# A change to a kernel

A Trainium2 kernel in raw Bass. Each change is traced through the code before it is run; then its result is given, and at the end why.

## The inputs

From the reference program:

~~~python
kernel_name = 'mk_hybrid_d1_jaxref_r8_1fccc2'
~~~

The reference program's inputs, by name, type and shape:

~~~text
L0_attn_a_x: float32 [8, 512, 128]
L0_attn_a_W_qkv: float32 [128, 3072]
L0_attn_a_RF: float32 [16, 64, 64]
L0_attn_a_W_out: float32 [1024, 128]
L0_attn_a_b_out: float32 [128]
L0_attn_b_w_qkvb: float32 [3088, 128]
L0_attn_b_w_o: float32 [128, 1024]
L0_attn_b_ln_g: float32 [128]
L0_attn_b_ln_b: float32 [128]
L0_ffn_Wr: float32 [128, 8]
L0_ffn_W1: float32 [8, 128, 512]
L0_ffn_W2: float32 [8, 512, 128]
~~~

## The kernel

This version passes the check below. Parts that the changes do not touch are left out, as marked.

~~~python
from contextlib import ExitStack
import concourse.bass as bass
from concourse import mybir
F32 = mybir.dt.float32
U32 = mybir.dt.uint32
ALU = mybir.AluOpType
ACT = mybir.ActivationFunctionType
AX_X = mybir.AxisListType.X
P = 128
BATCH, SEQ, DIM = 8, 512, 128
NT = SEQ // P
HEADS, DH = 16, 64
PAIRS = HEADS // 2
HD = HEADS * DH
STAB = 1e-6
LN_EPS = 1e-5
EPS = 1e-5
EXPERTS, FF = 8, 512
FC = FF // P
TOKENS = BATCH * SEQ
SLOTS, HID_SLOTS, W1_SLOTS, W1_AHEAD = 20, 4, 6, 4
BLOCKS = 2 * TOKENS // P + EXPERTS - 1
REGION = TOKENS + P
UNUSED = EXPERTS * REGION
ROW = DIM + 2
NOWHERE = 2 * TOKENS
A_FULL, A_TAILS = 40, 31
B_FULL, B_TAILS = (24, 40), 32
T = BATCH
NG = SEQ // P
TOK = P * T
BL = P // T
NTAU = P // BL
SCALE = float(DH) ** -0.5
EXPS = 3
class Kernel:
    def __init__(self, nc, ctx):
        self.nc, self.ctx = nc, ctx
        self.passed = self.sem("passed")
    def sem(self, name):
        return self.ctx.enter_context(self.nc.semaphore(name))
    def sb(self, ctx, name, shape, dt=F32):
        return ctx.enter_context(self.nc.sbuf_tensor(name, shape, dt))
    def pb(self, ctx, name, shape=(P, 512), dt=F32):
        return ctx.enter_context(self.nc.psum_tensor(name, list(shape), dt))
def wait_apart(eng, sem, value, passed):
    eng.wait_ge(sem, value)
    eng.sem_inc(passed, 1)
# ... lines 49 to 70 left out
    def root(self, pool, minus_half, k, first=0, last=None):
        last = self.n if last is None else last
        pool.wait_ge(self.var_ready, k + 1)
        pool.tensor_tensor(self.rstd[:, first:last], self.var_eps[:, first:last], minus_half[:, first:last], ALU.pow)\
            .then_inc(self.rstd_ready, 1)
# ... lines 76 to 80 left out
class Router:
    STEPS = 16
    def __init__(self, K, C, ctx, tag, bank, tiles, ids, rows, more_slots=()):
        self.C, self.bank, self.tiles, self.ids, self.rows = C, bank, tiles, ids, rows
# ... lines 85 to 96 left out
        self.before = K.sb(ctx, f"{tag}_before", [P, NT, EXPERTS])
# ... lines 98 to 114 left out
    def use(self, slot, earlier):
        self.slot, self.earlier = slot, earlier
        self.sent, self.place_id = self.sents[slot], self.place_ids[:, slot, :, :]
# ... lines 118 to 121 left out
    def then(self, dve, ins, r, step):
        ins.then_inc(self.route_step, 1)
        dve.wait_ge(self.route_step, r * self.STEPS + step)
    def statistics(self, dve, r):
        self.ln.statistics(dve, self.tiles(r), r)
# ... lines 127 to 195 left out
    def turned(self, act, r):
        act.wait_ge(self.xnT_done, r + 1)
        act.copy(self.xnT[:, :], self.bank[:, :]).then_inc(self.xnT_ready, 1)
    def exponent(self, act, r):
        act.wait_ge(self.gap_ready, r + 1)
        act.activation(self.ratio[:, :], self.gap[:, :], ACT.Exp).then_inc(self.ratio_ready, 1)
    def root(self, pool, r):
        self.ln.root(pool, self.C["minus_half"], r)
    def send_one(self, pool, r, i):
        if i == 0:
            wait_apart(pool, self.place_ready, r + 2, self.ln.passed)
        n, k = i // 2, i % 2
        pool.indirect_dma_start(self.rows, bass.IndirectOffsetOnAxis(self.place_id[:, k, n:n + 1], 0),
                                self.sent[:, n, k, :], None).then_inc(self.sent_done[self.slot], 16)
    def send(self, pool, r):
        for i in range(2 * NT):
            self.send_one(pool, r, i)
    def sent_all(self, sp, uses):
        for sem, n in zip(self.sent_done, uses):
            wait_apart(sp, sem, n * 2 * NT * 16, self.ln.passed)
class BlockTable:
    PARTS = 4
    def __init__(self, K, C, tag, rows, scratch, bounds):
        self.C, self.rows, self.scratch, self.bounds = C, rows, scratch, bounds
# ... lines 220 to 232 left out
    def area(self, a, b):
        o, self.offset = self.offset, self.offset + a * b
        return self.scratch[:, o:self.offset].rearrange("p (a b) -> p a b", a=a)
    def store_unused(self, sp):
        sp.dma_start(self.rows[UNUSED:UNUSED + P, :], self.C["filler"][:, :]).then_inc(self.filler_stored, 16)
# ... lines 238 to 242 left out
    def tails_stored(self, sp):
        sp.wait_ge(self.filler_stored, 16 * (EXPERTS + 1))
    def then(self, dve, ins):
        self.steps += 1
        ins.then_inc(self.table_step, 1)
        dve.wait_ge(self.table_step, self.steps)
    def make(self, dve, phase):
        for i in range(self.PARTS):
            self.part(dve, phase, i)
# ... lines 252 to 276 left out
        rows, ends = self.n_blocks.unsqueeze(1).to_broadcast([P, EXPERTS + 1, EXPERTS]), self.ends
# ... lines 278 to 290 left out
    def starts(self, dve, phase, lo, hi, last, regions):
# ... lines 292 to 305 left out
        if not last:
# ... lines 307 to 311 left out
            else:
                self.then(dve, dve.tensor_tensor(self.used, taken, self.capped[:, 0:EXPERTS], ALU.subtract))
def load_experts(eng, C, inp, w_in):
    for e in range(EXPERTS):
        eng.dma_start(C["w1"][:, e, :], inp["W1"][e]).then_inc(w_in, 16)
        eng.dma_start(C["w2"][:, e, :, :], inp["W2"][e].rearrange("(a p) c -> p a c", p=P)).then_inc(w_in, 16)
def store_less_last(dve, rows, done, last):
    n = rows.shape[1]
# ... lines 320 to 323 left out
class AttentionWeights:
    FILLS = 14
    def __init__(self, K, C, A, early, later, widest, banks):
        self.C, self.A, self.banks = C, A, banks
# ... lines 328 to 339 left out
    def reads(self, n):
        return n // 2 + 1
    def wait_read(self, pe, n):
        pe.wait_ge(self.bank_read[n % 2], self.reads(n))
    def all_read(self, pe):
        for n in (len(self.fills) - 2, len(self.fills) - 1):
            self.wait_read(pe, n)
    def load_qkv(self, sp, inp):
        for sem, lo, hi in ((0, HD, 2 * HD), (1, 0, HD), (1, 2 * HD, 3 * HD)):
            sp.dma_start(self.w_qkv[:, lo:hi], inp["W_qkv"][:, lo:hi]).then_inc(self.w_in[sem], 16)
    def load_blocks(self, act, inp):
        act.wait_ge(self.ident_step, 2)
        for hh in range(2):
            rows = slice(hh * DH, (hh + 1) * DH)
            act.dma_start(self.rf_blk[rows, :, hh, :], inp["RF"].rearrange("(p e) d r -> e d p r", e=2)[hh]).then_inc(self.blk_in, 16)
            act.dma_start(self.wout_blk[rows, :, hh, :],
                          inp["W_out"].rearrange("(p e d) c -> e d p c", e=2, d=DH)[hh]).then_inc(self.blk_in, 16)
    def constants(self, pool):
        C, step = self.C, self.ident_step
# ... lines 359 to 371 left out
        C, A, step = self.C, self.A, self.ident_step
# ... lines 373 to 383 left out
    RANKS, CONSTANTS = 8, 13
    def masks(self, dve):
        C = self.C
# ... lines 387 to 400 left out
    MASKS = 6
    def tables(self, dve):
        C = self.C
# ... lines 404 to 460 left out
class MemoryWeights:
    FILLS = 9
    def __init__(self, K, C):
        self.C = C
# ... lines 465 to 467 left out
    @staticmethod
    def load(sp, C, inp):
        qkvb = inp["w_qkvb"].rearrange("(p e r) c -> e r p c", e=2, r=3 * DH + 1)
        for kind in range(3):
            for hh in range(2):
                sp.dma_start(C["b_rows"][hh * DH:(hh + 1) * DH, kind * PAIRS:(kind + 1) * PAIRS, :],
                             qkvb[hh, kind * DH:(kind + 1) * DH]).then_inc(C["brows_in"], 16)
        sp.dma_start(C["beta_rows"][:, 0, :], inp["w_qkvb"].rearrange("(h r) c -> h r c", h=HEADS)[:, 3 * DH, :])\
            .then_inc(C["brows_in"], 16)
        sp.dma_start(C["wo_rows"][:, :], inp["w_o"]).then_inc(C["brows_in"], 16)
    @staticmethod
    def less_last(dve, C):
        dve.wait_ge(C["brows_in"], 128)
        for i in range(6):
            store_less_last(dve, C["b_rows"][:, 4 * i:4 * i + 4, :], (C["brows_less"], 2 * i), 1.0 if i < 4 else 0.0)
        store_less_last(dve, C["beta_rows"][:, :, :], (C["brows_less"], 12), 0.0)
    def turn(self, pe, banks):
        C, ident = self.C, self.C["ident"]
        for n in range(self.FILLS):
            b = banks[n % len(banks)]
            if n >= len(banks):
                pe.wait_ge(self.bank_read, self.read0 + n - len(banks) + 1)
            if n < 6:
                for j in range(4):
                    ins = pe.transpose(b[:, j * P:(j + 1) * P], C["b_rows"][:, 4 * n + j, :], ident[:, :])
            elif n == 6:
                ins = pe.transpose(b[:, 0:HEADS], C["beta_rows"][:, 0, :], ident[0:HEADS, 0:HEADS])
            else:
                for j in range(4):
                    q = 4 * (n - 7) + j
                    ins = pe.transpose(b[:, j * P:(j + 1) * P], C["wo_rows"][:, q * P:(q + 1) * P], ident[:, :])
            ins.then_inc(self.bank_full, 1)
    def read(self, act, banks):
        C = self.C
        for n in range(self.FILLS):
            b = banks[n % len(banks)]
            act.wait_ge(self.bank_full, self.full0 + n + 1)
            if n < 6:
                dst, o = (C["b_qkT"], n) if n < 4 else (C["b_vT"], n - 4)
                ins = act.copy(dst[:, o * 512:o * 512 + 512], b[:, :])
            elif n == 6:
                ins = act.copy(C["b_betaT"][:, 0:HEADS], b[:, 0:HEADS])
            else:
                ins = act.copy(C["b_oT"][:, 4 * (n - 7):4 * (n - 7) + 4, :], b[:, :].rearrange("p (a c) -> p a c", a=4))
            ins.then_inc(self.bank_read, 1)
def linear_attention(K, C, A, inp, normd, rows, parts):
    nc = K.nc
    x = C["x"]
    with ExitStack() as ctx:
        xn = [K.sb(ctx, f"a_xn{i}", [P, NT, DIM]) for i in range(2)]
        xnT = [K.sb(ctx, f"a_xnT{i}", [P, SEQ]) for i in range(2)]
        phik = K.sb(ctx, "phik", [P, NT, HD])
        phiqT = [K.sb(ctx, f"phiqT{i}", [P, PAIRS, SEQ]) for i in range(2)]
        rn_wide = K.sb(ctx, "a_rn_wide", [P, PAIRS, SEQ])
        kxT = K.sb(ctx, "kxT", [P, HD])
        kv = [K.sb(ctx, f"kv{i}", [P, PAIRS, DIM + 1]) for i in range(2)]
        ksum_blk = K.sb(ctx, "ksum_blk", [P, PAIRS, 32])
        norm = K.sb(ctx, "a_norm", [P, P])
        rnorm = K.sb(ctx, "a_rnorm", [P, P])
        ln = LayerNorm(K, ctx, "a_ln", NT)
        ring = [K.pb(ctx, f"a_ring{i}") for i in range(2)]
        wide_bank = [K.pb(ctx, f"a_wide{i}") for i in range(4)]
        y_bank = K.pb(ctx, "a_y")
        t_bank = K.pb(ctx, "a_t")
        x_in = [K.sem(f"x_in{i}") for i in range(3)]
        rn_stored = K.sem("a_rn_stored")
        rn_loaded = [K.sem(f"a_rn_loaded{i}") for i in range(2)]
        xn_ready = K.sem("a_xn_ready")
        ring_full = K.sem("a_ring_full")
        ring_read = K.sem("a_ring_read")
        kx_done = K.sem("a_kx_done")
        kxT_ready = K.sem("a_kxT_ready")
        kv_done = K.sem("a_kv_done")
        kv_ready = K.sem("a_kv_ready")
        ksum_ready = K.sem("a_ksum_ready")
        norm_done = K.sem("a_norm_done")
        norm_step = K.sem("a_norm_step")
        rnorm_ready = K.sem("a_rnorm_ready")
        spread_done = K.sem("a_spread_done")
        phiq_scaled = K.sem("a_phiq_scaled")
        bias_added = K.sem("a_bias_added")
        y_done = K.sem("a_y_done")
        y_added = K.sem("a_y_added")
        FEATURES, SLOTS = 16, 17
        def y_of(t):
            return ring[0] if t == BATCH - 2 else y_bank
        KV_PARTS = ((0, 3, 2), (3, 6, 3), (6, 8, 0))
        DATA = DIM - 1
        def feature_slot(t, k):
            return SLOTS * t + 1 + k
        def tiles(t):
            return [x[:, t * NT + n, :] for n in range(NT)]
        def x_of(t):
            return x[:, t * NT:(t + 1) * NT, :]
        def data_tiles(t):
            return [x[:, t * NT + n, 0:DATA] for n in range(NT)]
        def over_batches(body):
            for t in range(BATCH):
                body(t, t % 2)
        def has_next(t, ahead):
            return t + ahead < BATCH
        router = Router(K, C, ctx, "f_route", t_bank, tiles, lambda t: C["part_ids"][:, t * NT:(t + 1) * NT, :],
                        rows)
        LAST = BATCH - 1
        F = ExpertLayer.FLOATS
        phik_flat = phik[:, :, :].rearrange("p n c -> p (n c)")
        phiq_flat = phiqT[LAST % 2 - 1][:, :, :].rearrange("p a n -> p (a n)")
        rn_flat = rn_wide[:, :, :].rearrange("p a n -> p (a n)")
        o, W = F["w1_now"] + F["blkT"], F["hidT"]
        wide_y = (phiq_flat.shape[1] - W) // DIM
        homes = {"w1_now": phik_flat[:, 0:F["w1_now"]], "blkT": phik_flat[:, F["w1_now"]:o], "hidT": phiq_flat[:, 0:W],
                 "blk": [rn_flat[:, u * ROW:(u + 1) * ROW] for u in range(ExpertLayer.BLOCK_SLOTS)],
                 "y": [phiq_flat[:, W + u * DIM:W + (u + 1) * DIM] for u in range(wide_y)]
                 + [phik_flat[:, o + u * DIM:o + (u + 1) * DIM] for u in range(ExpertLayer.BLOCK_SLOTS - wide_y)]}
        block_table = BlockTable(K, C, "f", rows, rn_flat[:, ExpertLayer.BLOCK_SLOTS * ROW:][:, 0:1280], ((0, A_FULL), (A_FULL, BLOCKS)))
        ffn = ExpertLayer(K, C, ctx, "f", 0, rows, parts, homes, wide_bank[0:2], ring, wide_bank[2:4])
        later = phiqT[1][:, :, :].rearrange("p a n -> p (a n)")
        weights = AttentionWeights(K, C, A, phik_flat, later, rn_flat, wide_bank + [y_bank, t_bank])
        block = ctx.enter_context(nc.Block())
        def route_slot(r):
            router.use(r % 2, r // 2)
        @block.sync
        def _(sp):
            def spread_norm(t):
                wait_apart(sp, rnorm_ready, t + 1, K.passed)
                for half in range(2 if t > 0 else 0):
                    wait_apart(sp, rn_loaded[half], 32 * t, K.passed)
                for j in range(4):
                    sp.dma_start(normd[:, j * P:(j + 1) * P], rnorm[32 * j:32 * j + HEADS, :]).then_inc(rn_stored, 16)
                wait_apart(sp, rn_stored, 64 * (t + 1), K.passed)
                if t > 0:
                    sp.wait_ge(phiq_scaled, 8 * t)
                for half in range(2):
                    for hh in range(2):
                        sp.dma_start(rn_wide[hh * DH:(hh + 1) * DH, 4 * half:4 * half + 4, :],
                                     normd.rearrange("(p e) s -> e p s", e=2)[hh, 4 * half:4 * half + 4].partition_broadcast(DH))\
                            .then_inc(rn_loaded[half], 16)
            weights.load_qkv(sp, inp)
            for t in range(BATCH):
                sp.dma_start(x_of(t), inp["x"][t].rearrange("(p g) c -> p g c", p=P)).then_inc(x_in[min(t, 2)], 16)
                if t == 1:
                    sp.dma_start(C["b_out"][:, :], inp["b_out"].partition_broadcast(P)).then_inc(x_in[2], 16)
                    sp.dma_start(C["w_r"][:, :], inp["Wr"]).then_inc(x_in[2], 16)
                    wait_apart(sp, weights.blk_in, 64, K.passed)
            sp.dma_start(C["ln_g"][:, :], inp["ln_g"].partition_broadcast(P)).then_inc(x_in[2], 16)
            sp.dma_start(C["ln_b"][:, :], inp["ln_b"].partition_broadcast(P)).then_inc(x_in[2], 16)
            MemoryWeights.load(sp, C, inp)
            sp.wait_ge(weights.masks_ready, 5)
            block_table.store_unused(sp)
            load_experts(sp, C, inp, C["w_in"][0])
            for t in range(LAST):
                spread_norm(t)
            wait_apart(sp, block_table.table_ready, 1, K.passed)
            wait_apart(sp, phiq_scaled, 8 * LAST, K.passed)
            router.sent_all(sp, (BATCH // 2 - 1, BATCH // 2 - 1))
            for j in range(BLOCKS):
                if 0 <= j - A_TAILS < EXPERTS:
                    block_table.store_tail(sp, j - A_TAILS)
                if j == A_FULL:
                    block_table.tails_stored(sp)
                    wait_apart(sp, block_table.table_ready, 2, K.passed)
                    router.sent_all(sp, (BATCH // 2, BATCH // 2))
                ffn.fetch(sp, j)
            load_first_part(sp, K, C, ffn, parts, 0)
        @block.tensor
        def _(pe):
            def transposes(t, par):
# ... lines 635 to 771 left out
            for j in range(BLOCKS):
# ... lines 773 to 780 left out
                elif j in (11, 13, 16):
                    route_slot(LAST)
                    (router.turn, router.score, router.rank)[(11, 13, 16).index(j)](pe, LAST)
        @block.scalar
        def _(act):
            def turned(t, par):
                act.wait_ge(ring_full, SLOTS * t + 1)
                act.copy(xnT[par][:, :], ring[par][:, :]).then_inc(ring_read, 1)
            def features(t, par, ks):
                for k in ks:
                    act.wait_ge(ring_full, feature_slot(t, k) + 1)
                    dst = phik[:, k // 2, (k % 2) * 512:(k % 2) * 512 + 512] if k < 8 else phiqT[par][:, k - 8, :]
                    act.activation(dst, ring[(par + 1 + k) % 2][:, :], ACT.Relu).then_inc(ring_read, 1)
            def body(t, par):
                more = has_next(t, 1)
                if t > 1:
                    route_slot(t - 2)
                    router.exponent(act, t - 2)
                for half in range(2):
                    act.wait_ge(kx_done, 2 * t + half + 1)
                    act.copy(kxT[:, half * 512:half * 512 + 512], wide_bank[half][:, :]).then_inc(kxT_ready, 1)
                if more:
                    features(t + 1, 1 - par, range(0, 2))
                for i, (a, b, bank) in enumerate(KV_PARTS):
                    act.wait_ge(kv_done, 3 * t + i + 1)
                    act.copy(kv[par][:, a:b, :], wide_bank[bank][:, 0:(b - a) * (DIM + 1)].rearrange("p (a c) -> p a c", a=b - a))\
                        .then_inc(kv_ready, 1)
                if more:
                    features(t + 1, 1 - par, range(2, 11))
                    if t > 0:
                        route_slot(t - 1)
                        router.turned(act, t - 1)
                    features(t + 1, 1 - par, range(11, FEATURES))
                if has_next(t, 2):
                    turned(t + 2, par)
            weights.load_blocks(act, inp)
            for n in range(1, len(weights.fills), 2):
                weights.read(act, act.copy, n)
            turned(0, 0)
            features(0, 0, range(FEATURES))
            turned(1, 1)
            over_batches(body)
            ffn.turned(act, 0)
            ffn.turned(act, 1)
            ffn.relu(act, 0)
            for j in range(BLOCKS):
                if j + 2 < BLOCKS:
                    ffn.turned(act, j + 2)
                if j + 1 < BLOCKS:
                    ffn.relu(act, j + 1)
                ffn.weigh(act, j)
                if j == 3:
                    router.turned(act, LAST - 1)
                elif j == 7:
                    router.exponent(act, LAST - 1)
                elif j == 11:
                    router.turned(act, LAST)
                elif j == 15:
                    router.exponent(act, LAST)
            load_first_part(act, K, C, ffn, parts, 1)
        def pace(t, i):
            if i == 1:
# ... lines 843 to 845 left out
            return y_done, NT * (t - 1) + min(i - 2, NT)
        @block.gpsimd
        def _(pool):
            def body(t, par):
                if has_next(t, 2):
                    ln.root(pool, C["minus_half"], t + 2)
                if t > 1:
                    route_slot(t - 2)
                for i in range(2 * NT if t > 1 else 0):
                    if i and t < LAST:
                        sem, count = pace(t, i)
                        wait_apart(pool, sem, count, K.passed)
                    router.send_one(pool, t - 2, i)
                if 0 < t < LAST:
                    route_slot(t - 1)
                    router.root(pool, t - 1)
            weights.constants(pool)
            pool.wait_ge(weights.masks_ready, 4)
            ln.root(pool, C["minus_half"], 0)
            ln.root(pool, C["minus_half"], 1)
            weights.later_constants(pool)
            over_batches(body)
            router.root(pool, LAST - 1)
            for j in range(BLOCKS):
                ffn.scatter(pool, j)
                if j == 1:
                    router.root(pool, LAST)
                elif j == 10:
                    route_slot(LAST - 1)
                    router.send(pool, LAST - 1)
                elif j == 16:
                    route_slot(LAST)
                    router.send(pool, LAST)
        @block.vector
        def _(dve):
            def normalize(t, par):
# ... lines 882 to 998 left out
class ExpertLayer:
    BLOCK_SLOTS = SLOTS
    FLOATS = {"blkT": HID_SLOTS * P, "hidT": HID_SLOTS * FC * P, "w1_now": W1_SLOTS * FF}
    def __init__(self, K, C, ctx, tag, n_use, rows, parts, homes, t_bank, hid_bank, y_bank):
        self.K, self.C, self.rows, self.parts = K, C, rows, parts
        self.first, self.n_use = n_use * BLOCKS, n_use
        self.w_in = C["w_in"][n_use]
# ... lines 1006 to 1012 left out
    def taker(self, j):
        return "w1_copied" if self.shared and j % 2 else "w1_ready"
    def takes(self, j):
        return (0 if self.taker(j) == "w1_copied" else self.first) + sum(self.taker(i) == self.taker(j) for i in range(j + 1))
    def slot(self, j):
        return self.first + j, j % SLOTS
    def of_pair(self, q, rounds):
        whole = sum(j % SLOTS // 2 == q for j in range(BLOCKS))
        return 16 * (self.n_use * whole + min(2 * rounds, whole))
# ... lines 1022 to 1027 left out
    def stored(self, sp):
        for q in range(SLOTS // 2):
            sp.wait_ge(self.F["y_stored"][q], self.of_pair(q, BLOCKS))
    def scatter(self, pool, j):
        b, u = self.slot(j)
        wait_apart(pool, self.F["y_ready"], b + 1, self.K.passed)
        pool.indirect_dma_start(self.parts, bass.IndirectOffsetOnAxis(self.blk[u][:, DIM + 1:ROW].bitcast(U32), 0),
                                self.y[u], None, bounds_check=2 * TOKENS - 1, oob_is_err=False)\
            .then_inc(self.F["y_stored"][u // 2], 16)
    def weights_loaded(self, pe):
        pe.wait_ge(self.w_in, 32 * EXPERTS)
# ... lines 1039 to 1074 left out
    def take(self, copy, eng, j):
        b = self.first + j
        e = eng.value_load(self.C["table"][0:1, 1, j:j + 1], min_val=0, max_val=EXPERTS - 1)
        if b >= W1_SLOTS:
            eng.wait_ge(self.F["hid_done"], b - W1_SLOTS + 1)
        copy(self.w1_now[:, b % W1_SLOTS, :], self.C["w1"][:, bass.ds(e, 1), :].rearrange("p a f -> p (a f)"))\
            .then_inc(self.F[self.taker(j)], 1)
    def weigh(self, eng, j):
        b, u = self.slot(j)
        eng.wait_ge(self.F["y_done"], b + 1)
        eng.activation(self.y[u], self.y_bank[j % 2][:, 0:P], ACT.Copy, scale=self.blk[u][:, DIM:DIM + 1])\
            .then_inc(self.F["y_ready"], 1)
def load_first_part(eng, K, C, ffn, parts, k):
    ffn.stored(eng)
    wait_apart(eng, ffn.F["w1_ready"], ffn.takes(BLOCKS - 1), K.passed)
    group = parts.rearrange("(k t p g) c -> k g p t c", k=2, t=T, p=P)[k, 0]
    for half, sem in enumerate((C["first_half"], C["part_in"][0])):
        t = slice(half * T // 2, (half + 1) * T // 2)
        eng.dma_start(C["first_part"][:, k, t, :], group[:, t, :]).then_inc(sem, 16)
class FinalSum:
    SLOTS = 4
    def __init__(self, K, C, part, parts, out, part_in):
        self.x, self.part, self.parts, self.out, self.part_in = C["x"], part, parts, out, part_in
        self.sum_step, self.x_stored = K.sem("sum_step"), K.sem("x_stored")
    def x_of(self, t):
        return self.x[:, t * NT:(t + 1) * NT, :]
    def load(self, sp):
        for t in range(BATCH):
            if t >= self.SLOTS:
                sp.wait_ge(self.sum_step, 2 * (t - self.SLOTS) + 2)
            for k in range(2):
                sp.dma_start(self.part[:, t % self.SLOTS, k, :, :],
                             self.parts.rearrange("(k t p g) c -> k t p g c", k=2, t=BATCH, p=P)[k, t])\
                    .then_inc(self.part_in[t % self.SLOTS], 16)
    def store(self, act):
        for t in range(BATCH):
            act.wait_ge(self.sum_step, 2 * t + 2)
            act.dma_start(self.out[t].rearrange("(p g) c -> p g c", p=P), self.x_of(t)).then_inc(self.x_stored, 16)
        act.wait_ge(self.x_stored, 16 * BATCH)
    def add(self, dve):
        for t in range(BATCH):
            dve.wait_ge(self.part_in[t % self.SLOTS], 32 * (t // self.SLOTS + 2))
            for k in range(2):
                if k:
                    dve.wait_ge(self.sum_step, 2 * t + 1)
                dve.tensor_tensor(self.x_of(t), self.x_of(t), self.part[:, t % self.SLOTS, k, :, :], ALU.add)\
                    .then_inc(self.sum_step, 1)
def delta_memory(K, C, cd, gd, inp, rows, parts, out):
    nc = K.nc
    x = C["x"]
    QH = HEADS // 4
    with ExitStack() as ctx:
        h = K.sb(ctx, "b_h", [P, 2, T, DIM])
        hT = K.sb(ctx, "b_hT", [P, 2, TOK])
        exps = K.sb(ctx, "b_exp", [P, EXPS, 512])
        kq = K.sb(ctx, "b_kq", [P, 2, 2, TOK])
        gram = C["wide"][:, :].rearrange("p (a b k h) -> p a b k h", a=NTAU, b=32, k=2)
        outT = K.sb(ctx, "b_outT", [P, 2, T, 2, DH])
        res = outT[:, 0, :, :, :].rearrange("p t j c -> p t (j c)")
        v = K.sb(ctx, "b_v", [P, NTAU, HD])
        spread_flat = C["early"][:, :]
        part_homes = [None, v[:, 0:2, :].rearrange("p k (t c) -> p k t c", t=T)] \
            + [spread_flat[:, i * 2 * HD:(i + 1) * 2 * HD].rearrange("p (k t c) -> p k t c", k=2, t=T) for i in range(2)]
        coef = K.sb(ctx, "b_coef", [P, T, T, 2, HEADS])
        sums = K.sb(ctx, "b_sums", [P, 2, T, 2, HEADS])
        rsum = K.sb(ctx, "b_rsum", [P, T, 2, HEADS])
        den = K.sb(ctx, "b_den", [P, T, 2, HEADS])
        rden = K.sb(ctx, "b_rden", [P, T, 2, HEADS])
        beta = K.sb(ctx, "b_beta", [P, T, HEADS])
        gamma = K.sb(ctx, "b_gamma", [P, T, HEADS])
        key_scale = K.sb(ctx, "b_key_scale", [P, T, HEADS])
        out_scale = K.sb(ctx, "b_out_scale", [P, T, HEADS])
        prod = K.sb(ctx, "b_prod", [P, T, T, HEADS])
        mix = K.sb(ctx, "b_mix", [P, T, T, HEADS])
        mix_tok = K.sb(ctx, "b_mix_tok", [P, NTAU, T, HEADS])
        spread = C["early"][:, :].rearrange("p (i h a t b) -> p i h a t b", i=2, h=QH, a=NTAU, t=T)
        own = K.sb(ctx, "b_own", [P, T])
        own_wide = K.sb(ctx, "b_own_wide", [P, 2, T])
        sums_raw = prod[:, 0:4, :, :].rearrange("p a t h -> p (a t h)").rearrange("p (a t b) -> p a t b", a=2, t=T)
        ln = LayerNorm(K, ctx, "b_ln", T)
        ln_out = LayerNorm(K, ctx, "b_ln_out", T)
        ring = [K.pb(ctx, f"b_ring{i}") for i in range(4)]
        g_bank = [K.pb(ctx, f"b_g{i}") for i in range(2)]
        s_bank = K.pb(ctx, "b_s")
        r_bank = K.pb(ctx, "b_r")
        names = ["h_ready", "hT_full", "hT_ready", "v_full", "v_ready", "kq_full", "exp_ready", "kq_ready",
                 "gram_done", "gram_read0", "gram_read1", "sums_read", "beta_logit", "beta_exp", "solve_step",
                 "gram_stored0", "gram_stored1", "coef_loaded", "mix_ready", "mix_stored", "tok_loaded", "own_step", "spread_built", "late_built",
                 "mixed_full", "outT_ready", "att_done", "att_read", "normed", "scaled", "shifted", "x_ready", "parts_added"]
        S = {n: K.sem(f"b_{n}") for n in names}
        part_in = C["part_in"]
        def x_tile(g, t):
            return x[:, g + t * NG, :]
        def x_group(g):
            return x[:, 0:BATCH * NT, :].rearrange("p (t g) c -> p g t c", g=NG)[:, g, :, :]
        def routed_ids(m, j):
            return C["part_ids"][:, :, :].rearrange("p (t g) k -> p g t k", g=NG)[:, m, 4 * j:4 * j + 4, :]
        def quarter(tokens, j):
            return tokens.rearrange("c (e a f n) -> c e f a n", e=2, f=2, n=BL // 2 * T)[:, j % 2, j // 2, :, :]
        kq_flat = kq[:, :, :, :].rearrange("p a b n -> p (a b n)")
        v_flat = v[:, :, :].rearrange("p a c -> p (a c)")
        F = ExpertLayer.FLOATS
        hT_flat = hT[:, :, :].rearrange("p a n -> p (a n)")
        homes, o = {}, 0
        for name in ("hidT", "blkT"):
            homes[name] = v_flat[:, o:o + F[name]]
            o += F[name]
        homes["y"] = [v_flat[:, o + u * DIM:o + (u + 1) * DIM] for u in range(SLOTS)]
        o += SLOTS * DIM
        SENT = NT * 2 * ROW
        late_sents = [v_flat[:, o + i * SENT:o + (i + 1) * SENT].rearrange("p (n k c) -> p n k c", n=NT, k=2) for i in range(2)]
        homes["w1_now"] = kq_flat[:, 0:F["w1_now"]]
        in_hT = 2 * TOK // ROW
        kq_rest = kq_flat[:, F["w1_now"]:F["w1_now"] + (SLOTS - in_hT) * ROW]
        homes["blk"] = [hT_flat[:, u * ROW:(u + 1) * ROW] for u in range(in_hT)] \
            + [kq_rest[:, u * ROW:(u + 1) * ROW] for u in range(SLOTS - in_hT)]
        late_res = h[:, 0, :, :]
        router = Router(K, C, ctx, "g_route", r_bank, None, None, rows, late_sents)
        ffn = ExpertLayer(K, C, ctx, "g", 1, rows, parts, homes, (s_bank, g_bank[0]), ring[0:2], ring[2:4])
        block_table = BlockTable(K, C, "g", rows, exps[:, :, :].rearrange("p a n -> p (a n)"),
                                 ((0, B_FULL[0]), B_FULL, (B_FULL[1], BLOCKS)))
        final = FinalSum(K, C, spread[:, :, :, :, :, :].rearrange("p i h a t b -> p (i h a t b)")
                         .rearrange("p (i k g c) -> p i k g c", i=FinalSum.SLOTS, k=2, g=NT), parts, out, part_in)
        weights = MemoryWeights(K, C)
        weight_banks = ring + g_bank
        def route(r):
            m, j = r // 2, r % 2
            router.use(*((r % 2, r // 2) if r < 6 else (r - 4, 0)))
            router.tiles = lambda _: [x_tile(m, 4 * j + n) for n in range(NT)]
            router.ids = lambda _: routed_ids(m, j)
            return r
        def routes_of_mixing(m):
            return (2 * m - 2, 2 * m - 1) if m in (1, 2) else (4,) if m == NG - 1 else None
        def res_of(m):
            return late_res if m == 2 else res
        def value_bank(k):
            return ring[k % 4 if k < 8 else (k + 2) % 4]
        block = ctx.enter_context(nc.Block())
        def scale_and_add(dve, m, i):
            if i == 0:
                dve.wait_ge(S["normed"], m + 1)
                dve.tensor_tensor(res_of(m), res_of(m), C["ln_g"][:, :].unsqueeze(1).to_broadcast([P, T, DIM]), ALU.mult)\
                    .then_inc(S["scaled"], 1)
            else:
                dve.wait_ge(S["scaled"], m + 1)
                dve.wait_ge(S["shifted"], m + 1)
                dve.tensor_tensor(x_group(m), x_group(m), res_of(m), ALU.add).then_inc(S["x_ready"], 1)
        def store_products(eng, g, first):
            wait_apart(eng, S["gram_read0"], (g + 1) * PAIRS, K.passed)
            wait_apart(eng, S["gram_read1"], (g + 1) * PAIRS, K.passed)
            if g > 0:
                wait_apart(eng, S["coef_loaded"], g * 16, K.passed)
            for b in range(first, BL, 2):
                eng.dma_start(gd.rearrange("(j a b) s n -> j b s a n", j=2, b=T)[b // T, b % T],
                              gram[b * T:(b + 1) * T, :, (b % 4) * T:(b % 4 + 1) * T, :, :]
                              .rearrange("p a t k h -> p a (t k h)")).then_inc(S[f"gram_stored{first}"], 16)
        @block.sync
        def _(sp):
            def load_coef(g):
                for i in range(2):
                    wait_apart(sp, S[f"gram_stored{i}"], (g + 1) * 8 * BL, K.passed)
                if g > 0:
                    sp.wait_ge(S["mix_ready"], g)
                sp.dma_start(coef[:, :, :, :, :].rearrange("p s t k h -> p (s t k h)"), gd.rearrange("b s n -> b (s n)"))\
                    .then_inc(S["coef_loaded"], 16)
            def store_mix(m):
                sp.wait_ge(S["mix_ready"], m + 1)
                if m > 0:
                    wait_apart(sp, S["tok_loaded"], m * 32, K.passed)
                sp.dma_start(cd.rearrange("b s n -> b (s n)"), mix[:, :, :, :].rearrange("p s t h -> p (s t h)"))\
                    .then_inc(S["mix_stored"], 16)
            def load_mix(m):
                wait_apart(sp, S["mix_stored"], (m + 1) * 16, K.passed)
                if m > 0:
                    sp.wait_ge(S["spread_built"], 2 * m)
                    sp.wait_ge(S["late_built"], 2 * m)
                for j in range(2):
                    sp.dma_start(mix_tok[j * DH:(j + 1) * DH, :, :, :].rearrange("p a t h -> p a (t h)"),
                                 cd.rearrange("(j a b) s n -> j (b s) a n", j=2, b=T)[j]).then_inc(S["tok_loaded"], 16)
            for g in range(1, NG):
                if g == 2:
                    wait_apart(sp, weights.bank_read, weights.read0 + weights.FILLS, K.passed)
                for k in range(2):
                    sp.dma_start(part_homes[g][:, k, :, :],
                                 parts.rearrange("(k t p g) c -> k g p t c", k=2, t=T, p=P)[k, g]).then_inc(part_in[g], 16)
            store_products(sp, 0, 0)
            load_coef(0)
            for g in range(1, NG):
                store_mix(g - 1)
                load_mix(g - 1)
                store_products(sp, g, 0)
                load_coef(g)
            load_experts(sp, C, inp, C["w_in"][1])
            store_mix(NG - 1)
            load_mix(NG - 1)
            block_table.store_unused(sp)
            wait_apart(sp, block_table.table_ready, 1, K.passed)
            wait_apart(sp, S["kq_ready"], 32 * NG, K.passed)
            wait_apart(sp, S["gram_done"], PAIRS * NG, K.passed)
            wait_apart(sp, S["v_ready"], 16 * NG, K.passed)
            router.sent_all(sp, (2, 2))
            for j in range(BLOCKS):
                if j == B_FULL[0]:
                    wait_apart(sp, block_table.table_ready, 2, K.passed)
                    router.sent_all(sp, (3, 3))
                elif j == B_FULL[1]:
                    block_table.tails_stored(sp)
                    wait_apart(sp, block_table.table_ready, 3, K.passed)
                    router.sent_all(sp, (3, 3, 1, 1))
                ffn.fetch(sp, j)
                if 0 <= j - B_TAILS < EXPERTS:
                    block_table.store_tail(sp, j - B_TAILS)
            ffn.stored(sp)
            final.load(sp)
        @block.gpsimd
        def _(pool):
            def own_block():
# ... lines 1292 to 1303 left out
                pool.tensor_tensor(x_group(m), x_group(m), C["ln_b"][:, :].unsqueeze(1).to_broadcast([P, T, DIM]), ALU.add)\
                    .then_inc(S["shifted"], 1)
            def root(r):
                router.root(pool, route(r))
            def send(r):
                router.send(pool, route(r))
            pool.memset(hT[3 * DH // 2:P, :, :], 1.0).then_inc(C["brows_less"], 1)
            pool.wait_ge(C["brows_less"], 15)
            ln.root(pool, C["minus_half"], 0, 0, T // 2)
            pool.wait_ge(ln.rstd_ready, 1)
            ln.root(pool, C["minus_half"], 1, T // 2, T)
            own_block()
            shift(0)
            ln.root(pool, C["minus_half"], 2)
            store_products(pool, 0, 1)
            shift(1)
            ln.root(pool, C["minus_half"], 3)
            store_products(pool, 1, 1)
            ln.root(pool, C["minus_half"], 4)
            ln_out.root(pool, C["minus_half"], 0)
            shift(2)
            root(0)
            root(1)
            store_products(pool, 2, 1)
            send(0)
            ln_out.root(pool, C["minus_half"], 1)
            shift(3)
            send(1)
            root(2)
            root(3)
            store_products(pool, 3, 1)
            send(2)
            ln_out.root(pool, C["minus_half"], 2)
            for i in range(2 * NT):
                if i == NT:
                    root(4)
                router.send_one(pool, route(3), i)
            for i in range(2 * NT):
                if i == NT:
                    root(5)
                    ln_out.root(pool, C["minus_half"], 3)
                router.send_one(pool, route(4), i)
            for j in range(BLOCKS):
                ffn.scatter(pool, j)
                if j == 1:
                    root(6)
                elif j == 3:
                    for i in range(2 * NT):
                        if i == NT:
                            root(7)
                        router.send_one(pool, route(5), i)
                elif j == 8:
                    send(6)
                elif j == 15:
                    send(7)
        @block.tensor
        def _(pe):
            def turn(g):
                for q in range(2):
                    pe.wait_ge(S["h_ready"], g + 2 if g else q + 1)
                    for j in range(4):
                        ins = pe.transpose(ring[q][:, j * P:(j + 1) * P].rearrange("c (a j b) -> c j a b", j=2, b=T),
                                           h[:, g % 2, 4 * q + j, :], C["ident"][:, :])
                    ins.then_inc(S["hT_full"], 1)
            def values(m):
                if m == 0:
                    pe.wait_ge(S["kq_ready"], 32)
                else:
                    pe.wait_ge(S["outT_ready"], 16 * m)
                for k in range(16):
                    if k == 8 and m + 1 < NG:
                        pe.wait_ge(S["v_ready"], 16 * m + 6)
                        turn(m + 1)
                    if k in (8, 9):
                        pe.wait_ge(S["v_ready"], 16 * m + k - 1)
                    elif k in (10, 11) and m + 1 < NG:
                        pe.wait_ge(S["hT_ready"], 2 * (m + 1) + k - 9)
                    elif k >= 4:
                        pe.wait_ge(S["v_ready"], 16 * m + k - 3)
                    pe.matmul(value_bank(k)[:, :], hT[:, m % 2, (k // 2) * P:(k // 2 + 1) * P],
                              C["b_vT"][:, (k % 2) * 512:(k % 2) * 512 + 512], start=True, stop=True)\
                        .then_inc(S["v_full"], 1)
                    if m == 2 and k == 4:
                        routing(routes_of_mixing(1)[1], 2)
                if m == NG - 1:
                    routing(routes_of_mixing(2)[1], 2)
            def routing(r, step):
                if step == 0:
                    router.turn(pe, route(r))
                elif step == 1:
                    router.score(pe, route(r))
                else:
                    router.rank(pe, route(r))
            def keys_and_queries(g):
                pe.wait_ge(S["hT_ready"], 2 * g + 2)
                if g > 0:
                    pe.wait_ge(S["v_ready"], 16 * g)
                    pe.wait_ge(S["sums_read"], g)
# ... lines 1402 to 1498 left out
            for j in range(BLOCKS):
# ... lines 1500 to 1504 left out
                for r, at in ((5, (2, 3, 7)), (6, (11, 12, 15)), (7, (20, 21, 24))):
                    if j in at:
                        routing(r, at.index(j))
        @block.scalar
        def _(act):
            def turned(g):
# ... lines 1511 to 1580 left out
            def take(j):
                if ffn.taker(j) == "w1_copied":
                    ffn.take(act.copy, act, j)
# ... lines 1584 to 1613 left out
            final.store(act)
        @block.vector
        def _(dve):
            steps = [0]
# ... lines 1618 to 1621 left out
            def h_tiles(g):
                return [h[:, g % 2, t, :] for t in range(T)]
            def statistics(g):
                ln.statistics(dve, [x_tile(g, t) for t in range(T)], g + 1)
# ... lines 1626 to 1629 left out
            def unit_sums():
                then(dve.reciprocal(rsum[:, :, :, :], sums[:, 0, :, :, :]))
# ... lines 1632 to 1644 left out
            def reciprocals():
                then(dve.tensor_scalar(rden[:, :, :, :], den[:, :, :, :], EPS, None, ALU.add))
                then(dve.reciprocal(rden[:, :, :, :], rden[:, :, :, :]))
# ... lines 1648 to 1658 left out
            def scale_keys():
                then(dve.tensor_tensor(coef[:, :, :, 0, :], coef[:, :, :, 0, :], key_scale[:, :, :].unsqueeze(1)
                                       .to_broadcast([P, T, T, HEADS]), ALU.mult))
# ... lines 1662 to 1673 left out
            def scale_out():
                dve.tensor_tensor(mix[:, :, :, :], mix[:, :, :, :], out_scale[:, :, :].unsqueeze(1)
                                  .to_broadcast([P, T, T, HEADS]), ALU.mult).then_inc(S["mix_ready"], 1)
# ... lines 1677 to 1688 left out
            SOLVE_PARTS = 7 + T
            BEFORE = {1: 1, 2: 6, 3: 6}
            BESIDE = {1: (2, 4, 6, 8, 10, 11, 12, 13, 14, 15, 16, 17, 18, 20), 2: (0, 1, 3, 4, 6, 7, 9, 10, 12),
# ... lines 1692 to 1710 left out
            def take(j):
                if ffn.taker(j) == "w1_ready":
                    ffn.take(dve.tensor_copy, dve, j)
            def choose(r):
                router.choose(dve, route(r))
            def place(r):
                router.weigh(dve, route(r))
                router.placed(dve, r)
            def route_statistics(r):
                dve.wait_ge(S["x_ready"], r // 2 + 1)
                router.statistics(dve, route(r))
            def route_normalize(r):
                router.normalize(dve, route(r))
            def keys_and_queries(g):
# ... lines 1725 to 1753 left out
                if g > 0:
                    build(g - 1, 1)
            def residual(m):
                dve.wait_ge(S["att_done"], PAIRS * (m + 1))
                for q in range(2):
                    ins = dve.tensor_tensor(res_of(m)[:, 4 * q:4 * q + 4, :], h[:, m % 2, 4 * q:4 * q + 4, :],
                                            g_bank[q][:, :].rearrange("p (t c) -> p t c", t=4), ALU.add)
                ins.then_inc(S["att_read"], 1)
                dve.wait_ge(S["att_read"], m + 1)
            def output_statistics(m):
                ln_out.statistics(dve, [res_of(m)[:, t, :] for t in range(T)], m)
            def output_normalize(m):
                tiles = [res_of(m)[:, t, :] for t in range(T)]
                ln_out.apply(dve, tiles, tiles, m).then_inc(S["normed"], 1)
# ... lines 1768 to 1798 left out
            for i in range(1, BEFORE[2]):
                solve(1, i)
            residual(0)
            normalize(2)
            statistics(3)
            output_statistics(0)
            output_normalize(0)
            keys_and_queries(2)
            solve(2, 0)
            choose(0)
            place(0)
            solve(2, 1)
            solve(2, 2)
            choose(1)
            residual(1)
            normalize(3)
            output_statistics(1)
            place(1)
            for i in range(3, BEFORE[3]):
                solve(2, i)
            output_normalize(1)
            keys_and_queries(3)
            solve(3, 0)
            choose(2)
            place(2)
            for i in range(1, SOLVE_PARTS):
                solve(3, i)
            choose(3)
            residual(2)
            output_statistics(2)
            build(3, 0)
            place(3)
            build(3, 1)
            output_normalize(2)
            for i in range(2):
                scale_and_add(dve, 2, i)
            route_statistics(4)
            block_table.part(dve, 0, 0)
            block_table.part(dve, 0, 1)
            route_normalize(4)
            block_table.part(dve, 0, 2)
            block_table.part(dve, 0, 3)
            choose(4)
            dve.wait_ge(C["w_in"][1], 32 * EXPERTS)
            for j in range(W1_AHEAD):
                take(j)
            place(4)
            route_statistics(5)
            residual(3)
            output_statistics(3)
            for j in range(BLOCKS):
                if j + W1_AHEAD < BLOCKS:
                    take(j + W1_AHEAD)
                if j == 0:
                    route_normalize(5)
                elif j == 2:
                    output_normalize(3)
                elif j in (3, 4):
                    scale_and_add(dve, 3, j - 3)
                elif j == 5:
                    choose(5)
                elif j == 6:
                    route_statistics(6)
                elif j == 8:
                    place(5)
                elif j == 9:
                    route_normalize(6)
                elif j == 10:
                    route_statistics(7)
                elif j in (11, 12):
                    block_table.part(dve, 1, j - 11)
                elif j == 13:
                    choose(6)
                elif j in (14, 16):
                    block_table.part(dve, 1, 2 + (j - 14) // 2)
                elif j == 17:
                    place(6)
                elif j == 18:
                    route_normalize(7)
                elif j == 22:
                    choose(7)
                elif j == 25:
                    place(7)
                elif 26 <= j < 26 + BlockTable.PARTS:
                    block_table.part(dve, 2, j - 26)
            final.add(dve)
def build(nc, a):
    inp = {"x": a["L0_attn_a_x"], "W_qkv": a["L0_attn_a_W_qkv"], "RF": a["L0_attn_a_RF"], "W_out": a["L0_attn_a_W_out"],
           "b_out": a["L0_attn_a_b_out"], "w_qkvb": a["L0_attn_b_w_qkvb"], "w_o": a["L0_attn_b_w_o"],
           "ln_g": a["L0_attn_b_ln_g"], "ln_b": a["L0_attn_b_ln_b"], "Wr": a["L0_ffn_Wr"], "W1": a["L0_ffn_W1"],
           "W2": a["L0_ffn_W2"]}
    gd = nc.dram_tensor("gram_compact", [P, T, T * 2 * HEADS], F32, kind="Internal").ap()
    normd = nc.dram_tensor("norm_compact", [HEADS, SEQ], F32, kind="Internal").ap()
    cd = nc.dram_tensor("mix_compact", [P, T, T * HEADS], F32, kind="Internal").ap()
    rows = nc.dram_tensor("expert_rows", [UNUSED + P, ROW], F32, kind="Internal").ap()
    parts = nc.dram_tensor("expert_parts", [2 * TOKENS, DIM], F32, kind="Internal").ap()
    with ExitStack() as ctx:
        K = Kernel(nc, ctx)
        C = {
            "x": K.sb(ctx, "x", [P, BATCH * NT + 1, DIM]),
            "ident": K.sb(ctx, "ident", [P, P]),
            "b_out": K.sb(ctx, "b_out", [P, DIM]),
            "ln_g": K.sb(ctx, "ln_g", [P, DIM]),
            "ln_b": K.sb(ctx, "ln_b", [P, DIM]),
            "w_r": K.sb(ctx, "w_r", [P, EXPERTS]),
            "ones": K.sb(ctx, "ones", [P, P]),
            "earlier": K.sb(ctx, "earlier", [P, P]),
            "filler": K.sb(ctx, "filler", [P, ROW]),
            "part_ids": K.sb(ctx, "part_ids", [P, BATCH * NT, 2], U32),
            "block_rows": K.sb(ctx, "block_rows", [P, BLOCKS]),
            "regions": K.sb(ctx, "regions", [P, EXPERTS]),
            "below": K.sb(ctx, "below", [P, EXPERTS + 1, EXPERTS]),
            "minus_half": K.sb(ctx, "minus_half", [P, T]),
            "expert_ids": K.sb(ctx, "expert_ids", [P, EXPERTS]),
            "head_ind": K.sb(ctx, "head_ind", [P, 2, PAIRS, 32]),
            "b_qkT": K.sb(ctx, "b_qkT", [P, 2 * HD]),
            "b_vT": K.sb(ctx, "b_vT", [P, HD]),
            "b_betaT": K.sb(ctx, "b_betaT", [P, 32]),
            "b_oT": K.sb(ctx, "b_oT", [P, PAIRS, DIM]),
            "wide": K.sb(ctx, "wide", [P, 2 * EXPERTS * FF]),
            "table": K.sb(ctx, "table", [P, 2, BLOCKS], U32),
            "tail": K.sb(ctx, "tail", [P, EXPERTS], U32),
            "filled": K.sb(ctx, "filled", [P, EXPERTS]),
            "early": K.sb(ctx, "early", [P, 4 * HD]),
            "beta_rows": K.sb(ctx, "beta_rows", [HEADS, 1, DIM]),
            "w_in": [K.sem("w_in0"), K.sem("w_in1")],
            "brows_in": K.sem("brows_in"),
            "brows_less": K.sem("brows_less"),
            "part_in": [K.sem(f"b_part_in{g}") for g in range(NG)],
            "first_half": K.sem("b_first_half"),
            "bank_full": K.sem("w_bank_full"),
            "bank_read": [K.sem("w_bank_read0"), K.sem("w_bank_read1")],
        }
        C["ffn_sems"] = {name: K.sem(f"e_{name}") for name in ("blkT_done", "blkT_ready", "w1_ready", "w1_copied", "hid_done", "hid_ready", "y_done",
                                                               "y_ready")}
        C["ffn_sems"].update({name: [K.sem(f"e_{name}{i}") for i in range(SLOTS // 2)] for name in ("blk_in", "y_stored")})
        C["b_rows"] = C["early"][:, 0:3 * HD].rearrange("p (a c) -> p a c", a=3 * PAIRS)
        C["wo_rows"] = C["early"][:, 3 * HD:4 * HD]
        C["w1"] = C["wide"][:, 0:EXPERTS * FF].rearrange("p (e f) -> p e f", e=EXPERTS)
        C["first_part"] = C["wide"][:, 0:2 * T * DIM].rearrange("p (k t c) -> p k t c", k=2, t=T)
        C["w2"] = C["wide"][:, EXPERTS * FF:2 * EXPERTS * FF].rearrange("p (e a c) -> p e a c", e=EXPERTS, a=FC)
        with ExitStack() as actx:
            A = {
                "feat_q": K.sb(actx, "feat_q", [P, HD]),
                "feat_k": K.sb(actx, "feat_k", [P, HD]),
                "vo": K.sb(actx, "vo", [P, HEADS, DIM + 1]),
                "of_head": K.sb(actx, "of_head", [P, PAIRS, P]),
            }
            linear_attention(K, C, A, inp, normd, rows, parts)
        delta_memory(K, C, cd, gd, inp, rows, parts, a["out"])
_INS = ["L0_attn_a_x", "L0_attn_a_W_qkv", "L0_attn_a_RF", "L0_attn_a_W_out", "L0_attn_a_b_out", "L0_attn_b_w_qkvb",
        "L0_attn_b_w_o", "L0_attn_b_ln_g", "L0_attn_b_ln_b", "L0_ffn_Wr", "L0_ffn_W1", "L0_ffn_W2"]
def kernel(**inputs):
    import numpy as np
    import concourse.bacc as bacc
    from concourse.bass_utils import run_bass_kernel_spmd
    nc = bacc.Bacc("TRN2", target_bir_lowering=False, num_devices=1)
    arrays, args = {}, {}
    for name in _INS:
        arr = np.ascontiguousarray(inputs[name])
        arrays[f"in_{name}"] = arr
        args[name] = nc.dram_tensor(f"in_{name}", arr.shape, mybir.dt.from_np(arr.dtype), kind="ExternalInput").ap()
    args["out"] = nc.dram_tensor("out_x", (BATCH, SEQ, DIM), F32, kind="ExternalOutput").ap()
    build(nc, args)
    r = run_bass_kernel_spmd(nc, [arrays], core_ids=[0])
    return r.results[0]["out_x"]
~~~

## The check

Each version is built for the chip and then run in the instruction-level simulator with its race detector on. The run must end, and the outputs must be finite and agree with the reference within bounds. A version can fail by a data race, a semaphore race, a deadlock, NaN or inf, wrong values, a read of memory that it has not written, or a refusal by the build. The simulator fills memory that was never written with NaN and refuses most reads of bytes that still belong to an earlier tile. The race detector takes semaphore waits and drains, with what follows from them, as order. Queue order serves between TensorE's matmuls and transposes, except in the row-tile case below; on another engine it does not order a compute instruction's write after an earlier compute instruction's read, whatever the distance. It also counts as data races, when nothing orders them, two engines on one PSUM bank and 32-partition quadrant, reads included; two matmuls from different row tiles of one tiling mode into one bank and quadrant; and two Pool instructions in which different Q7 cores both read or both write the same 16 partitions, the cores being counted from each operand's start partition. A wait on an engine's compute instruction covers its earlier compute instructions. Most reads of SBUF or PSUM bytes last written under another tensor's name are refused, padding included.

## Change 1, to the kernel above

~~~diff
--- before.py
+++ after.py
@@ -510,7 +510,7 @@
             else:
                 ins = act.copy(C["b_oT"][:, 4 * (n - 7):4 * (n - 7) + 4, :], b[:, :].rearrange("p (a c) -> p a c", a=4))
             ins.then_inc(self.bank_read, 1)
-def linear_attention(K, C, A, inp, normd, rows, parts):
+def linear_attention(K, C, A, block, inp, normd, rows, parts):
     nc = K.nc
     x = C["x"]
     with ExitStack() as ctx:
@@ -583,7 +583,6 @@
         ffn = ExpertLayer(K, C, ctx, "f", 0, rows, parts, homes, wide_bank[0:2], ring, wide_bank[2:4])
         later = phiqT[1][:, :, :].rearrange("p a n -> p (a n)")
         weights = AttentionWeights(K, C, A, phik_flat, later, rn_flat, wide_bank + [y_bank, t_bank])
-        block = ctx.enter_context(nc.Block())
         def route_slot(r):
             router.use(r % 2, r // 2)
         @block.sync
@@ -1119,7 +1118,7 @@
                     dve.wait_ge(self.sum_step, 2 * t + 1)
                 dve.tensor_tensor(self.x_of(t), self.x_of(t), self.part[:, t % self.SLOTS, k, :, :], ALU.add)\
                     .then_inc(self.sum_step, 1)
-def delta_memory(K, C, cd, gd, inp, rows, parts, out):
+def delta_memory(K, C, block, cd, gd, inp, rows, parts, out):
     nc = K.nc
     x = C["x"]
     QH = HEADS // 4
@@ -1209,7 +1208,6 @@
             return late_res if m == 2 else res
         def value_bank(k):
             return ring[k % 4 if k < 8 else (k + 2) % 4]
-        block = ctx.enter_context(nc.Block())
         def scale_and_add(dve, m, i):
             if i == 0:
                 dve.wait_ge(S["normed"], m + 1)
@@ -1937,6 +1935,7 @@
         C["w1"] = C["wide"][:, 0:EXPERTS * FF].rearrange("p (e f) -> p e f", e=EXPERTS)
         C["first_part"] = C["wide"][:, 0:2 * T * DIM].rearrange("p (k t c) -> p k t c", k=2, t=T)
         C["w2"] = C["wide"][:, EXPERTS * FF:2 * EXPERTS * FF].rearrange("p (e a c) -> p e a c", e=EXPERTS, a=FC)
+        block = ctx.enter_context(nc.Block())
         with ExitStack() as actx:
             A = {
                 "feat_q": K.sb(actx, "feat_q", [P, HD]),
@@ -1944,8 +1943,8 @@
                 "vo": K.sb(actx, "vo", [P, HEADS, DIM + 1]),
                 "of_head": K.sb(actx, "of_head", [P, PAIRS, P]),
             }
-            linear_attention(K, C, A, inp, normd, rows, parts)
-        delta_memory(K, C, cd, gd, inp, rows, parts, a["out"])
+            linear_attention(K, C, A, block, inp, normd, rows, parts)
+        delta_memory(K, C, block, cd, gd, inp, rows, parts, a["out"])
 _INS = ["L0_attn_a_x", "L0_attn_a_W_qkv", "L0_attn_a_RF", "L0_attn_a_W_out", "L0_attn_a_b_out", "L0_attn_b_w_qkvb",
         "L0_attn_b_w_o", "L0_attn_b_ln_g", "L0_attn_b_ln_b", "L0_ffn_Wr", "L0_ffn_W1", "L0_ffn_W2"]
 def kernel(**inputs):
~~~

### Trace

1. Hunks in order.
   - `linear_attention` takes a `block` argument.
   - Its own `block = ctx.enter_context(nc.Block())` goes.
   - `delta_memory` takes `block`.
   - Its own Block goes.
   - `build` enters one Block on the outer `ctx`, after the C tensors and before `actx`.
   - Both calls pass it.
   No shape, index or semaphore value changes. What goes is the Block boundary between the phases. Touched indirectly: all SBUF and PSUM that phase A frees and phase B allocates again.

2. Are semaphores recycled? `Kernel.sem` enters `self.ctx`, which is the context of `build`, so phase A's semaphores stay live. `C["ffn_sems"]` counts on through `self.first = n_use * BLOCKS` (71). No value restarts, so there is no fault here.

3. Does a second `@block.sync` on one Block build? No printed line shows how the builder treats that. It is left open and not counted.

4. SBUF addresses, assuming stack allocation from the end of C.
   - Phase A: feat_q 0, feat_k 4096, vo 8192, of_head 16448, xn 20544, xnT 24640, phik 28736, phiqT0 45120, phiqT1 61504, rn_wide 77888 to 94272.
   - Phase B: h 0, hT 8192, exps 16384, kq 22528, outT 38912, v 47104 to 79872, coef after it.
   The earliest new writes are SP's DMA to `part_homes[1]` and Pool's hT memset.

5. SP writes v[:,0:2], bytes 47104 to 55296, over phiqT0, home of hidT (45120 to 53312) and of y slots. Is that ordered? SP ends phase A in `load_first_part`: `ffn.stored(eng)` waits for each `y_stored` pair. Each scatter waited `y_ready` b+1, ACT's `weigh` waited `y_done`, and TensorE's hidT reads precede that. The y reads by the scatters are covered by the full DMA counts. Closed. For g=2, SP waits `weights.bank_read` before writing `early`.

6. Pool: `pool.memset(hT[3 * DH // 2:P, :, :], 1.0)` has no wait in front and covers bytes of vo. Pool's last phase A instruction is `scatter(70)`, behind `wait_apart(pool, self.F["y_ready"], b + 1, ...)` with b=70, so value 71. That orders ACT's weigh 70 and TensorE's y matmul 70 with everything earlier on TensorE, vo reads included. This memset stands.

7. ACT also passes `ffn.stored`, so its later writes follow all scatters. DVE's opening additions are partly left out; a wait on `first_half` would put them after both loads. No fault is visible there.

8. PSUM. Eight banks, allocated in order.
   - Phase A: ring 0-1, wide 2-5, y 6, t 7.
   - Phase B: ring 0-3, g_bank 4-5, s 6, r 7.
   In phase A, `ffn` takes t_bank = wide[0:2] (banks 2, 3), hid_bank = ring (0, 1), y_bank = wide[2:4] (4, 5).
   Phase B has `weight_banks = ring + g_bank`, and `MemoryWeights.turn` writes `banks[n % 6]`. It waits only `if n >= len(banks)`, so fills 0 to 5 go out with no wait in the loop.

9. Fills one at a time against ACT's last reads. Banks 0, 1: the relu reads of hid 69 and 70 must precede TensorE's y matmuls through `hid_ready`. Banks 2, 3: the last `turned` reads must precede TensorE's use of blkT. Those waits are among the left-out bodies, but the data dependence requires them.
   Fill 4 writes bank 4 = y_bank[0]. Block 70 (even) leaves its y there, and ACT reads it in `eng.activation(self.y[u], self.y_bank[j % 2][:, 0:P], ACT.Copy, ...)`. Fill 5 writes bank 5, read by weigh 69. Neither read feeds a later phase A matmul: reuse of bank 4 for block 70 needs only weigh 68.

10. Does anything else hold TensorE? A wait on `brows_less` for 15 ahead of `turn` would do it, since Pool's memset is the 15th increment and comes after `y_ready` 71. A wait for 14 would not: those appear to come from DVE's `less_last`. Pool itself waits for 15 in the printed lines, so TensorE has less need to. TensorE's caller lines are left out, so this stays unproved. Formerly the Block boundary stood between weigh 70 and fill 4.

11. The Trainium skill's PSUM page says engines touching one bank and quadrant must be kept apart by semaphore, whatever the address; the chip does not arbitrate. TensorE queue order does not reach ACT's read. The transposes of fill 4 cover all partitions and columns 0:512 of bank 4, the same bytes weigh 70 reads.

12. Remaining places: `rows` writes by the new `store_unused` and router sends come after SP's phase A waits; `gram` over w1/w2 in `wide` comes after long chains. Neither adds a fault.

13. Ranking: the likeliest first failure is TensorE's unguarded fill of banks 4 and 5 against ACT's last `weigh` reads, a data race unless an unseen TensorE wait closes it. Builder refusal of a reused Block ranks next. The forecast is a data race.

Verdict before the run: it fails with a data race (chance of passing: 30 in 100).

### Result

The version failed with a data race.

~~~text
PsumBankConflict: PSUM bank conflict (core 0): Activation READ(a_wide2) and the earlier PE WRITE(b_g0) both use PSUM bank 4, partitions 0-31, and nothing orders them: the earlier instruction is PE instruction #1683 and engine Activation is only synchronized with PE instructions through #1663.
Prior Instruction I-12285 :  PE Matmult out=[dt.float32@b_g0_set+384:[[512, 128], [1, 128]]] in=[dt.float32@ident_set:[[128, 128], [1, 128]], dt.float32@early_set+2432:[[4096, 128], [1, 128]]] start_tensor_calc=True stop_tensor_calc=True is_transpose=True tile_size=(128, 128) tile_position=(0, 0)  update:S[w_bank_full]++1
Current Instruction I-7146 : ACT Activation wait:S[e_y_done]>=71 out=[dt.float32@phiqT0_set+3328:[[4096, 128], [1, 128]]] in=[dt.float32@a_wide2_set:[[512, 128], [1, 128]], 0, dt.float32@a_rn_wide_set+1428:[[4096, 128], [1, 1]], 0] func=ActivationFunctionType.Copy  update:S[e_y_ready]++1
~~~

## Trying a fix

Step 9 found it: `a_wide2` and `b_g0` are bank 4; `e_y_done`>=71 with slot 10 is `weigh` 70, and `early`+2432, row 19, is fill 4, `j` 3. Fills 4 and 5 must follow `y_ready` 71, the last increment that phase A makes.

~~~diff
--- before.py
+++ after.py
@@ -488,4 +488,6 @@
             if n >= len(banks):
                 pe.wait_ge(self.bank_read, self.read0 + n - len(banks) + 1)
+            if n == 4:
+                pe.wait_ge(C["ffn_sems"]["y_ready"], BLOCKS)
             if n < 6:
                 for j in range(4):
~~~

`BLOCKS` is 64 + 7 = 71, and every `y_ready` increment comes from ScalarE in order, so the wait covers `weigh` 69 and 70 before either bank is filled. ScalarE needs nothing from phase B first, so no deadlock follows. Later increments are ordered after the counted ones. The other banks are covered by earlier waits. The remaining risk is a second overlap between phases in SBUF, behind lines left out. Chance of passing: 77 in 100.

The patched version passed the check.

The run confirms that a wait for `y_ready` 71 ahead of fill 4 cures the fault; the patched version was not run on a chip. It covers fill 5 too, and keeps the shared Block. Fill 5 by itself needs only `weigh` 69, that is `y_ready` 70, but it stands behind fill 4 in TensorE's queue and fill 4 must wait for `weigh` 70, so with the fills in this order no lawful overlap of the two with `weigh` 70 is given up. The forecast's "every `y_ready` increment" and "The other banks are covered by earlier waits" rest partly on left-out lines: the printed calls of `weigh` on ScalarE are those of phase A.

## Why change 1 failed

The deciding rule is bank × quadrant: two engines on one PSUM bank and quadrant need an order between them, whatever the columns. It stands in the check and in the Trainium skill's PSUM page. Before the change, phase A's Block closed with its `with ExitStack() as ctx`; that this held the engines apart is inferred from the runs. A chip can be harmed: fill 4's first transpose overwrites columns that `weigh` reads.

The trace in hindsight. Steps 8 to 10 decided it: fill 4 in bank 4 against `weigh` 70, exactly the pair printed.

Step 11 is false in "columns 0:512 of bank 4, the same bytes weigh 70 reads": `weigh` reads `[:, 0:P]`, columns 0:128. The reported transpose writes 384:512, so that pair meets by bank only.

Step 12 holds for the sends: `send_one` issues the router sends on Pool, after `store_products(pool, 2, 1)`, whose wait on `coef_loaded` is met only by DMAs that SP issues after its phase A waits.

The doubt of step 3 is settled: the shared Block built and ran, and the patched version passed with it. So is that of step 10: fill 4 ran with no order against `weigh` 70, so TensorE had not waited for 15 on `brows_less`, which would have supplied one. Bank 5 against `weigh` 69 was not reported, and the patch orders it as well. Step 7 leaned on left-out DVE lines.

To carry over. When a change merges two Blocks whose PSUM banks are reused under new names, check for each bank's first new access that its engine waits, directly or through others, for the last access, read or write, that each other engine makes in the old phase; a first-fill loop that skips its wait may have relied on the boundary.
